# A change to a kernel

A Trainium2 kernel in Tile for eight cores. Each change is traced through the code before it is run; then its result is given, and at the end why.

## The inputs

From the reference program:

~~~python
kernel_name = 'mk_conv_seq_d1_conv_nchw512_abba49'
_drawn_inputs = setup_float32
def setup_float32(seed: int = 0):
    np.random.seed(seed)
    _w = jnp.asarray
    def _rec_inputs():
        import jax
        import jax.numpy as jnp
        _gk = jax.random.key(0)
        x = 7.22e-05 + 1 * jax.random.normal(jax.random.fold_in(_gk, 1), (16, 512, 32, 32), jnp.float32)
        return x
    x = _rec_inputs()
    def _L0_conv_setup():
        import jax, jax.numpy as jnp
        import numpy as np
        import math
        B, C, H, W = (16, 512, 32, 32)
        GROUPS = 32
        EPS = 1e-05
        def group_norm(x, w, b):
            Bx, Cx, Hx, Wx = x.shape
            xg = x.reshape(Bx, GROUPS, Cx // GROUPS, Hx, Wx)
            mean = xg.mean(axis=(2, 3, 4), keepdims=True)
            var = xg.var(axis=(2, 3, 4), keepdims=True)
            xg = (xg - mean) * jax.lax.rsqrt(var + EPS)
            xn = xg.reshape(Bx, Cx, Hx, Wx)
            return xn * w[None, :, None, None] + b[None, :, None, None]
        key = jax.random.key(0)
        ks = jax.random.split(key, 4)
        x = jax.random.normal(ks[0], (B, C, H, W), dtype=jnp.float32)
        gn_w = jnp.ones((C,), dtype=jnp.float32)
        gn_b = jnp.zeros((C,), dtype=jnp.float32)
        qkv_w = jax.random.normal(ks[1], (3 * C, C), dtype=jnp.float32) * (1.0 / math.sqrt(C))
        qkv_b = jnp.zeros((3 * C,), dtype=jnp.float32)
        out_w = jax.random.normal(ks[2], (C, C), dtype=jnp.float32) * (1.0 / math.sqrt(C))
        out_b = jnp.zeros((C,), dtype=jnp.float32)
        return {'x': x, 'gn_w': gn_w, 'gn_b': gn_b, 'qkv_w': qkv_w, 'qkv_b': qkv_b, 'out_w': out_w, 'out_b': out_b}
    _L0_conv_all = _L0_conv_setup()
    _L0_conv_in = {k: v for k, v in _L0_conv_all.items() if k in ('gn_w', 'gn_b', 'qkv_w', 'qkv_b', 'out_w', 'out_b', )}
    del _L0_conv_all
    return {
        "x": x,
        "L0_conv_gn_w": _L0_conv_in["gn_w"],
        "L0_conv_gn_b": _L0_conv_in["gn_b"],
        "L0_conv_qkv_w": _L0_conv_in["qkv_w"],
        "L0_conv_qkv_b": _L0_conv_in["qkv_b"],
        "L0_conv_out_w": _L0_conv_in["out_w"],
        "L0_conv_out_b": _L0_conv_in["out_b"],
    }
def setup_float32(seed=0):
    import zlib
    import numpy as np
    out = dict(_drawn_inputs(seed))
    spreads = {'L0_conv_gn_w': (1.0, 0.6),
     'L0_conv_gn_b': (0.0, 0.1),
     'L0_conv_qkv_b': (0.0, 0.1),
     'L0_conv_out_b': (0.0, 0.1)}
    factors = {}
    for name, (base, spread) in spreads.items():
        noise = np.random.default_rng([zlib.crc32(name.encode()), seed]).standard_normal(out[name].shape)
        drawn = base * np.exp(spread * noise) if base else spread * noise
        out[name] = jnp.asarray(drawn.astype(out[name].dtype))
    for name, factor in factors.items():
        out[name] = (out[name] * factor).astype(out[name].dtype)
    return out
def setup_inputs():
    return {k: jnp.asarray(v).astype(jnp.bfloat16) for k, v in setup_float32(0).items()}
~~~

## The kernel

This version passes the check below.

~~~python
import math
import concourse.bass as bass
import concourse.tile as tile
from concourse import mybir
from concourse.libnrt import get_dma_mask_from_physical, logical_to_physical_core_id
BF = mybir.dt.bfloat16
F32 = mybir.dt.float32
ACT = mybir.ActivationFunctionType
ALU = mybir.AluOpType
AX = mybir.AxisListType
ET = mybir.EngineType
P = 128
C = 512
N = 1024
KT = 4
NT = 8
EPS = 1e-5
SCALE = 1.0 / math.sqrt(512.0)
def input_shard_spec():
    return {"x": (("core_a", "core_b", "hbm"), None, None, None)}
def kernel(tc, ins, outs):
    nc = tc.nc
    x, gn_w, gn_b = ins["x"], ins["L0_conv_gn_w"], ins["L0_conv_gn_b"]
    qkv_w, qkv_b = ins["L0_conv_qkv_w"], ins["L0_conv_qkv_b"]
    out_w, out_b = ins["L0_conv_out_w"], ins["L0_conv_out_b"]
    out = outs[0]
    groups = [list(range(8))]
    out_v = out[:, :, :, :].rearrange("(r t) c h w -> t r c (h w)", t=2)
    with (
        tc.sbuf_pool(name="const", bufs=1) as cp,
        tc.sbuf_pool(name="work", bufs=2) as wp,
        tc.sbuf_pool(name="small", bufs=4) as sp,
        tc.psum_pool(name="pS", bufs=2) as ps_big,
        tc.psum_pool(name="pA", bufs=4) as ps_acc,
        tc.tile_pool(name="dram", bufs=1, space=bass.MemoryType.DRAM) as dp,
    ):
        land = dp.tile([16, 8, P, 512], BF, name="land", addr_space="Local")
        wq = cp.tile([P, KT, C], BF, name="wq")
        wk = cp.tile([P, KT, C], BF, name="wk")
        wv = cp.tile([P, KT, C], BF, name="wv")
        wo = cp.tile([P, KT, C], BF, name="wo")
        xs = [cp.tile([P, KT, N], BF, name=f"x{b}") for b in range(2)]
        wq_d = qkv_w[0:C, :].rearrange("(k p) c -> p k c", p=P)
        wk_d = qkv_w[C : 2 * C, :].rearrange("(k p) c -> p k c", p=P)
        wv_d = qkv_w[2 * C : 3 * C, :].rearrange("(k p) c -> p k c", p=P)
        wo_d = out_w[:, :].rearrange("(k p) c -> p k c", p=P)
        x_d = [x[b].rearrange("(k p) h w -> p k (h w)", p=P) for b in range(2)]
        gw = cp.tile([P, KT], BF, name="gw")
        gb = cp.tile([P, KT], BF, name="gb")
        bq = cp.tile([P, KT], BF, name="bq")
        bv = cp.tile([P, KT], BF, name="bv")
        bo = cp.tile([P, KT], BF, name="bo")
        for k in range(KT):
            nc.sync.dma_start(xs[0][:, k, :], x_d[0][:, k, :])
        nc.scalar.dma_start(wq[:], wq_d)
        nc.scalar.dma_start(wk[:], wk_d)
        nc.gpsimd.dma_start(gw[:], gn_w[:].rearrange("(k p) -> p k", p=P))
        nc.gpsimd.dma_start(gb[:], gn_b[:].rearrange("(k p) -> p k", p=P))
        nc.gpsimd.dma_start(bq[:], qkv_b[0:C].rearrange("(k p) -> p k", p=P))
        nc.gpsimd.dma_start(bv[:], qkv_b[2 * C : 3 * C].rearrange("(k p) -> p k", p=P))
        nc.gpsimd.dma_start(bo[:], out_b[:].rearrange("(k p) -> p k", p=P))
        nc.scalar.dma_start(wo[:], wo_d)
        nc.scalar.dma_start(wv[:], wv_d)
        nc.sync.dma_start(xs[1][:], x_d[1])
        ident = cp.tile([P, P], BF, name="ident")
        nc.gpsimd.memset(ident[:], 0.0)
        nc.gpsimd.affine_select(
            out=ident[:], in_=ident[:], compare_op=ALU.not_equal, fill=1.0,
            base=0, pattern=[[-1, P]], channel_multiplier=1,
        )
        gavg = cp.tile([P, P], F32, name="gavg")
        nc.gpsimd.memset(gavg[:], 1.0 / 16.0)
        g3 = gavg[:].rearrange("p (g j) -> p g j", j=16)
        nc.gpsimd.affine_select(
            out=g3, in_=g3, compare_op=ALU.is_ge, fill=0.0,
            base=0, pattern=[[-16, 8], [0, 16]], channel_multiplier=1,
        )
        nc.gpsimd.affine_select(
            out=g3, in_=g3, compare_op=ALU.is_ge, fill=0.0,
            base=15, pattern=[[16, 8], [0, 16]], channel_multiplier=-1,
        )
        msb = cp.tile([P, KT, C], BF, name="msb")
        for j in range(KT):
            pm = ps_acc.tile([P, C], F32, name="acc")
            for k in range(KT):
                nc.tensor.matmul(pm[:], wq[:, k, j * P : (j + 1) * P], wk[:, k, :], start=k == 0, stop=k == KT - 1)
            nc.scalar.copy(msb[:, j, :], pm[:])
        kb = cp.tile([P, KT], F32, name="kb")
        pk = ps_acc.tile([P, C], F32, name="acc")
        for j in range(KT):
            for k in range(KT):
                nc.tensor.matmul(pk[:, j : j + 1], wk[:, k, j * P : (j + 1) * P], bq[:, k : k + 1], start=k == 0, stop=k == KT - 1)
        nc.vector.tensor_copy(kb[:], pk[:, 0:KT])
        hs = [cp.tile([P, KT, N], BF, name=f"h{b}") for b in range(2)]
        def groupnorm(b):
            for k in range(KT):
                st = sp.tile([P, 2, 6], F32, name="bst")
                for i in range(2):
                    nc.vector.bn_stats(st[:, i, :], xs[b][:, k, i * 512 : (i + 1) * 512])
                mv = sp.tile([P, 2], F32, name="mv")
                nc.vector.bn_aggr(mv[:], st[:].rearrange("p a s -> p (a s)"))
                sq = sp.tile([P, 2], F32, name="sq")
                nc.vector.tensor_copy(sq[:, 0:1], mv[:, 0:1])
                nc.vector.scalar_tensor_tensor(sq[:, 1:2], mv[:, 0:1], mv[:, 0:1], mv[:, 1:2], ALU.mult, ALU.add)
                pg = ps_acc.tile([P, C], F32, name="acc")
                nc.tensor.matmul(pg[:, 0:2], gavg[:], sq[:], start=True, stop=True)
                gm = sp.tile([P, 2], F32, name="gm")
                nc.vector.tensor_copy(gm[:], pg[:, 0:2])
                var = sp.tile([P, 4], F32, name="var")
                nc.vector.scalar_tensor_tensor(var[:, 0:1], gm[:, 0:1], gm[:, 0:1], gm[:, 1:2], ALU.mult, ALU.subtract)
                nc.vector.tensor_scalar(var[:, 1:2], var[:, 0:1], -1.0, EPS, ALU.mult, ALU.add)
                nc.scalar.activation(var[:, 2:3], var[:, 1:2], ACT.Ln)
                nc.scalar.activation(var[:, 3:4], var[:, 2:3], ACT.Exp, scale=-0.5)
                ad = sp.tile([P, 2], F32, name="ad")
                nc.vector.tensor_tensor(ad[:, 0:1], var[:, 3:4], gw[:, k : k + 1], ALU.mult)
                nc.vector.scalar_tensor_tensor(ad[:, 1:2], gm[:, 0:1], ad[:, 0:1], gb[:, k : k + 1], ALU.mult, ALU.subtract)
                nc.vector.tensor_scalar(hs[b][:, k, :], xs[b][:, k, :], ad[:, 0:1], ad[:, 1:2], ALU.mult, ALU.subtract)
        wot = cp.tile([P, KT, C], BF, name="wot")
        wpt = cp.tile([P, KT, C], BF, name="wpt")
        ob = cp.tile([P, KT], F32, name="ob")
        def prep_out():
            for j in range(KT):
                pt = ps_acc.tile([P, C], F32, name="acc")
                for i in range(KT):
                    nc.tensor.matmul(pt[:, i * P : (i + 1) * P], wo[:, i, j * P : (j + 1) * P], ident[:], start=True, stop=True)
                nc.scalar.copy(wot[:, j, :], pt[:])
            for j in range(KT):
                pm = ps_acc.tile([P, C], F32, name="acc")
                for k in range(KT):
                    nc.tensor.matmul(pm[:], wv[:, k, j * P : (j + 1) * P], wot[:, k, :], start=k == 0, stop=k == KT - 1)
                nc.scalar.copy(wpt[:, j, :], pm[:])
            pk = ps_acc.tile([P, C], F32, name="acc")
            for j in range(KT):
                for k in range(KT):
                    nc.tensor.matmul(pk[:, j : j + 1], wot[:, k, j * P : (j + 1) * P], bv[:, k : k + 1], start=k == 0, stop=k == KT - 1)
            nc.vector.tensor_tensor(ob[:], pk[:, 0:KT], bo[:], ALU.add)
        ts = [wp.tile([P, KT, N], BF, name="t") for b in range(2)]
        vs = [wp.tile([P, NT, C], BF, name="v") for b in range(2)]
        ats = [wp.tile([P, NT, N], BF, name="at") for b in range(2)]
        def t_proj(b):
            for hf in range(2):
                for j in range(KT):
                    pt = ps_acc.tile([P, C], F32, name="acc")
                    for k in range(KT):
                        nc.tensor.matmul(pt[:], msb[:, k, j * P : (j + 1) * P], hs[b][:, k, hf * 512 : (hf + 1) * 512], start=k == 0, stop=k == KT - 1)
                    nc.scalar.activation(ts[b][:, j, hf * 512 : (hf + 1) * 512], pt[:], ACT.Identity, bias=kb[:, j : j + 1])
        def v_proj(b):
            for i in range(NT):
                pv = ps_acc.tile([P, C], F32, name="acc")
                for k in range(KT):
                    nc.tensor.matmul(pv[:], hs[b][:, k, i * P : (i + 1) * P], wpt[:, k, :], start=k == 0, stop=k == KT - 1)
                nc.scalar.copy(vs[b][:, i, :], pv[:])
        def attn(b):
            for i in range(NT):
                pS = ps_big.tile([P, N], F32, name="S")
                for hf in range(2):
                    for k in range(KT):
                        nc.tensor.matmul(pS[:, hf * 512 : (hf + 1) * 512], ts[b][:, k, i * P : (i + 1) * P], hs[b][:, k, hf * 512 : (hf + 1) * 512], start=k == 0, stop=k == KT - 1)
                mx = sp.tile([P, 4], F32, name="mx")
                nc.vector.reduce_max(mx[:, 0:1], pS[:], axis=AX.X)
                nc.vector.tensor_scalar(mx[:, 1:2], mx[:, 0:1], -SCALE, None, ALU.mult)
                ab = wp.tile([P, N], BF, name="ab")
                nc.scalar.activation(ab[:], pS[:], ACT.Exp, bias=mx[:, 1:2], scale=SCALE, accum_out=mx[:, 2:3])
                nc.vector.reciprocal(mx[:, 3:4], mx[:, 2:3])
                dg = sp.tile([P, P], BF, name="dg")
                nc.vector.tensor_scalar(dg[:], ident[:], mx[:, 3:4], None, ALU.mult)
                for q in range(2):
                    pt = ps_acc.tile([P, C], F32, name="acc")
                    for j in range(4):
                        mb = q * 4 + j
                        nc.tensor.matmul(pt[:, j * P : (j + 1) * P], ab[:, mb * P : (mb + 1) * P], dg[:], start=True, stop=True)
                    nc.vector.tensor_copy(ats[b][:, q * 4 : (q + 1) * 4, i * P : (i + 1) * P], pt[:].rearrange("p (j n) -> p j n", j=4))
        arrive = {}
        def flush(cc, r):
            b, hf, ct = r // 8, (r // 4) % 2, r % 4
            cc.wait_inc(cc.sems[r], arrive[r], acquire=[land[r]])
            nc.sync.dma_start(
                out_v[b, 1:8, ct * P : (ct + 1) * P, hf * 512 : (hf + 1) * 512],
                land[r, 1:8],
            )
        def send(cc, r, o):
            b, hf, ct = r // 8, (r // 4) % 2, r % 4
            root_sum = 0
            for arm in tc.SwitchCoreId([ET.Pool, ET.SP], n=128):
                rank = arm.logical % 8
                root = logical_to_physical_core_id(arm.logical - rank)
                if rank == 0:
                    cc.wait_entry_barrier(synchronizes=[land[r]])
                    nc.sync.dma_start(out_v[b, 0, ct * P : (ct + 1) * P, hf * 512 : (hf + 1) * 512], o[:])
                    if r not in arrive:
                        base = arm.logical - rank
                        arrive[r] = sum(
                            bin(get_dma_mask_from_physical(logical_to_physical_core_id(base + s), root)).count("1")
                            for s in range(1, 8)
                        )
                    if r > 0:
                        flush(cc, r - 1)
                    if r == 15:
                        flush(cc, r)
                else:
                    cc.remote_dma(
                        land[r, rank], o[:], remote_sem=cc.sems[r],
                        pid=root % 8, routing_id=arm.pa.rid,
                        dma_engine_mask=get_dma_mask_from_physical(arm.pa.phys, root),
                    )
        def av(cc, b):
            for hf in range(2):
                for ct in range(KT):
                    po = ps_acc.tile([P, C], F32, name="acc")
                    for k in range(NT):
                        nc.tensor.matmul(po[:], vs[b][:, k, ct * P : (ct + 1) * P], ats[b][:, k, hf * 512 : (hf + 1) * 512], start=k == 0, stop=k == NT - 1)
                    r = b * 8 + hf * 4 + ct
                    o = cp.tile([P, 512], BF, name=f"o{r}")
                    nc.vector.scalar_tensor_tensor(o[:], po[:], ob[:, ct : ct + 1], xs[b][:, ct, hf * 512 : (hf + 1) * 512], ALU.add, ALU.add)
                    send(cc, r, o)
        with tc.collective(replica_groups=groups, shared_outs=[land[:]], sems=16) as cc:
            groupnorm(0)
            t_proj(0)
            prep_out()
            v_proj(0)
            attn(0)
            groupnorm(1)
            t_proj(1)
            v_proj(1)
            av(cc, 0)
            attn(1)
            av(cc, 1)
~~~

## The check

Each version is built for the chip and then run in the instruction-level simulator with its race detector on. The run must end, and the outputs must be finite and agree with the reference within bounds. A version can fail by a data race, a semaphore race, a deadlock, NaN or inf, wrong values, a read of memory that it has not written, or a refusal by the build. The simulator fills memory that was never written with NaN and refuses most reads of bytes that still belong to an earlier tile. Tile gives a tile its slot at its first write; tiles of one tag take their slots in the order in which the code first writes them, while other ready work may be reordered; a deadlock over slots is found when the kernel is built.

## Change 1, to the kernel above

~~~diff
--- before.py
+++ after.py
@@ -5,6 +5,7 @@
 from concourse.libnrt import get_dma_mask_from_physical, logical_to_physical_core_id
 BF = mybir.dt.bfloat16
 F32 = mybir.dt.float32
+I32 = mybir.dt.int32
 ACT = mybir.ActivationFunctionType
 ALU = mybir.AluOpType
 AX = mybir.AxisListType
@@ -16,6 +17,8 @@
 NT = 8
 EPS = 1e-5
 SCALE = 1.0 / math.sqrt(512.0)
+SUM_LO = 1e-18
+SUM_HI = 1e18
 def input_shard_spec():
     return {"x": (("core_a", "core_b", "hbm"), None, None, None)}
 def kernel(tc, ins, outs):
@@ -26,48 +29,59 @@
     out = outs[0]
     groups = [list(range(8))]
     out_v = out[:, :, :, :].rearrange("(r t) c h w -> t r c (h w)", t=2)
+    mm = nc.tensor.matmul
+    rounds = [(0, ct, 0, N) for ct in range(KT)] + [(1, ct, hf * 512, 512) for hf in range(2) for ct in range(KT)]
     with (
         tc.sbuf_pool(name="const", bufs=1) as cp,
-        tc.sbuf_pool(name="work", bufs=2) as wp,
+        tc.sbuf_pool(name="work", bufs=1) as wp,
+        tc.sbuf_pool(name="tmp", bufs=3) as tp,
         tc.sbuf_pool(name="small", bufs=4) as sp,
-        tc.psum_pool(name="pS", bufs=2) as ps_big,
+        tc.psum_pool(name="pS", bufs=4) as ps_s,
         tc.psum_pool(name="pA", bufs=4) as ps_acc,
         tc.tile_pool(name="dram", bufs=1, space=bass.MemoryType.DRAM) as dp,
     ):
-        land = dp.tile([16, 8, P, 512], BF, name="land", addr_space="Local")
+        land_d = dp.tile([4, 8, P, N], BF, name="land_d", addr_space="Local")
+        land_s = cp.tile([P, 8, 7, 512], BF, name="land_s")
+        def land(r, rank):
+            return land_d[r, rank] if r < 4 else land_s[:, r - 4, rank - 1, :]
+        def acc():
+            return ps_acc.tile([P, 512], F32, name="acc")
+        def sps():
+            return ps_s.tile([P, 512], F32, name="S")
         wq = cp.tile([P, KT, C], BF, name="wq")
         wk = cp.tile([P, KT, C], BF, name="wk")
         wv = cp.tile([P, KT, C], BF, name="wv")
         wo = cp.tile([P, KT, C], BF, name="wo")
         xs = [cp.tile([P, KT, N], BF, name=f"x{b}") for b in range(2)]
-        wq_d = qkv_w[0:C, :].rearrange("(k p) c -> p k c", p=P)
-        wk_d = qkv_w[C : 2 * C, :].rearrange("(k p) c -> p k c", p=P)
-        wv_d = qkv_w[2 * C : 3 * C, :].rearrange("(k p) c -> p k c", p=P)
-        wo_d = out_w[:, :].rearrange("(k p) c -> p k c", p=P)
         x_d = [x[b].rearrange("(k p) h w -> p k (h w)", p=P) for b in range(2)]
         gw = cp.tile([P, KT], BF, name="gw")
         gb = cp.tile([P, KT], BF, name="gb")
         bq = cp.tile([P, KT], BF, name="bq")
         bv = cp.tile([P, KT], BF, name="bv")
         bo = cp.tile([P, KT], BF, name="bo")
-        for k in range(KT):
-            nc.sync.dma_start(xs[0][:, k, :], x_d[0][:, k, :])
-        nc.scalar.dma_start(wq[:], wq_d)
-        nc.scalar.dma_start(wk[:], wk_d)
         nc.gpsimd.dma_start(gw[:], gn_w[:].rearrange("(k p) -> p k", p=P))
         nc.gpsimd.dma_start(gb[:], gn_b[:].rearrange("(k p) -> p k", p=P))
         nc.gpsimd.dma_start(bq[:], qkv_b[0:C].rearrange("(k p) -> p k", p=P))
         nc.gpsimd.dma_start(bv[:], qkv_b[2 * C : 3 * C].rearrange("(k p) -> p k", p=P))
         nc.gpsimd.dma_start(bo[:], out_b[:].rearrange("(k p) -> p k", p=P))
-        nc.scalar.dma_start(wo[:], wo_d)
-        nc.scalar.dma_start(wv[:], wv_d)
-        nc.sync.dma_start(xs[1][:], x_d[1])
+        with tc.manual_schedule(engines={ET.SP, ET.Activation}):
+            for k in range(KT):
+                (nc.sync if k % 2 == 0 else nc.scalar).dma_start(xs[0][:, k, :], x_d[0][:, k, :])
+            for k2 in range(2):
+                lo, hi = 2 * k2, 2 * k2 + 2
+                nc.sync.dma_start(wq[:, lo:hi, :], qkv_w[lo * P : hi * P, :].rearrange("(k p) c -> p k c", p=P))
+                nc.scalar.dma_start(wk[:, lo:hi, :], qkv_w[C + lo * P : C + hi * P, :].rearrange("(k p) c -> p k c", p=P))
+            nc.sync.dma_start(xs[1][:], x_d[1])
+            nc.sync.dma_start(wo[:], out_w[:, :].rearrange("(k p) c -> p k c", p=P))
+            nc.sync.dma_start(wv[:], qkv_w[2 * C : 3 * C, :].rearrange("(k p) c -> p k c", p=P))
         ident = cp.tile([P, P], BF, name="ident")
         nc.gpsimd.memset(ident[:], 0.0)
         nc.gpsimd.affine_select(
             out=ident[:], in_=ident[:], compare_op=ALU.not_equal, fill=1.0,
             base=0, pattern=[[-1, P]], channel_multiplier=1,
         )
+        ones = cp.tile([P, P], BF, name="ones")
+        nc.gpsimd.memset(ones[:], 1.0)
         gavg = cp.tile([P, P], F32, name="gavg")
         nc.gpsimd.memset(gavg[:], 1.0 / 16.0)
         g3 = gavg[:].rearrange("p (g j) -> p g j", j=16)
@@ -79,149 +93,238 @@
             out=g3, in_=g3, compare_op=ALU.is_ge, fill=0.0,
             base=15, pattern=[[16, 8], [0, 16]], channel_multiplier=-1,
         )
+        hs = [cp.tile([P, KT, N], BF, name=f"h{b}") for b in range(2)]
+        def gn_stats(b, k):
+            st = sp.tile([P, 2, 6], F32, name="bst")
+            for i in range(2):
+                nc.vector.bn_stats(st[:, i, :], xs[b][:, k, i * 512 : (i + 1) * 512])
+            sq = sp.tile([P, 4], F32, name="sq")
+            nc.vector.bn_aggr(sq[:, 0:2], st[:].rearrange("p a s -> p (a s)"))
+            nc.vector.tensor_tensor(sq[:, 2:3], sq[:, 0:1], sq[:, 0:1], ALU.mult)
+            return sq
+        def gn_apply(b, k, sq):
+            pg = acc()
+            mm(pg[:, 0:3], gavg[:], sq[:, 0:3], start=True, stop=True)
+            gm = sp.tile([P, 4], F32, name="gm")
+            nc.vector.tensor_copy(gm[:, 0:3], pg[:, 0:3])
+            var = sp.tile([P, 4], F32, name="var")
+            nc.vector.scalar_tensor_tensor(var[:, 0:1], gm[:, 0:1], gm[:, 0:1], gm[:, 2:3], ALU.mult, ALU.subtract)
+            nc.vector.scalar_tensor_tensor(var[:, 1:2], gm[:, 1:2], EPS, var[:, 0:1], ALU.add, ALU.subtract)
+            nc.scalar.activation(var[:, 2:3], var[:, 1:2], ACT.Ln)
+            nc.scalar.activation(var[:, 3:4], var[:, 2:3], ACT.Exp, scale=-0.5)
+            ad = sp.tile([P, 2], F32, name="ad")
+            nc.vector.tensor_tensor(ad[:, 0:1], var[:, 3:4], gw[:, k : k + 1], ALU.mult)
+            nc.vector.scalar_tensor_tensor(ad[:, 1:2], gm[:, 0:1], ad[:, 0:1], gb[:, k : k + 1], ALU.mult, ALU.subtract)
+            nc.vector.tensor_scalar(hs[b][:, k, :], xs[b][:, k, :], ad[:, 0:1], ad[:, 1:2], ALU.mult, ALU.subtract)
         msb = cp.tile([P, KT, C], BF, name="msb")
-        for j in range(KT):
-            pm = ps_acc.tile([P, C], F32, name="acc")
-            for k in range(KT):
-                nc.tensor.matmul(pm[:], wq[:, k, j * P : (j + 1) * P], wk[:, k, :], start=k == 0, stop=k == KT - 1)
-            nc.scalar.copy(msb[:, j, :], pm[:])
         kb = cp.tile([P, KT], F32, name="kb")
-        pk = ps_acc.tile([P, C], F32, name="acc")
-        for j in range(KT):
-            for k in range(KT):
-                nc.tensor.matmul(pk[:, j : j + 1], wk[:, k, j * P : (j + 1) * P], bq[:, k : k + 1], start=k == 0, stop=k == KT - 1)
-        nc.vector.tensor_copy(kb[:], pk[:, 0:KT])
-        hs = [cp.tile([P, KT, N], BF, name=f"h{b}") for b in range(2)]
-        def groupnorm(b):
-            for k in range(KT):
-                st = sp.tile([P, 2, 6], F32, name="bst")
-                for i in range(2):
-                    nc.vector.bn_stats(st[:, i, :], xs[b][:, k, i * 512 : (i + 1) * 512])
-                mv = sp.tile([P, 2], F32, name="mv")
-                nc.vector.bn_aggr(mv[:], st[:].rearrange("p a s -> p (a s)"))
-                sq = sp.tile([P, 2], F32, name="sq")
-                nc.vector.tensor_copy(sq[:, 0:1], mv[:, 0:1])
-                nc.vector.scalar_tensor_tensor(sq[:, 1:2], mv[:, 0:1], mv[:, 0:1], mv[:, 1:2], ALU.mult, ALU.add)
-                pg = ps_acc.tile([P, C], F32, name="acc")
-                nc.tensor.matmul(pg[:, 0:2], gavg[:], sq[:], start=True, stop=True)
-                gm = sp.tile([P, 2], F32, name="gm")
-                nc.vector.tensor_copy(gm[:], pg[:, 0:2])
-                var = sp.tile([P, 4], F32, name="var")
-                nc.vector.scalar_tensor_tensor(var[:, 0:1], gm[:, 0:1], gm[:, 0:1], gm[:, 1:2], ALU.mult, ALU.subtract)
-                nc.vector.tensor_scalar(var[:, 1:2], var[:, 0:1], -1.0, EPS, ALU.mult, ALU.add)
-                nc.scalar.activation(var[:, 2:3], var[:, 1:2], ACT.Ln)
-                nc.scalar.activation(var[:, 3:4], var[:, 2:3], ACT.Exp, scale=-0.5)
-                ad = sp.tile([P, 2], F32, name="ad")
-                nc.vector.tensor_tensor(ad[:, 0:1], var[:, 3:4], gw[:, k : k + 1], ALU.mult)
-                nc.vector.scalar_tensor_tensor(ad[:, 1:2], gm[:, 0:1], ad[:, 0:1], gb[:, k : k + 1], ALU.mult, ALU.subtract)
-                nc.vector.tensor_scalar(hs[b][:, k, :], xs[b][:, k, :], ad[:, 0:1], ad[:, 1:2], ALU.mult, ALU.subtract)
         wot = cp.tile([P, KT, C], BF, name="wot")
         wpt = cp.tile([P, KT, C], BF, name="wpt")
         ob = cp.tile([P, KT], F32, name="ob")
+        def prep_m():
+            pms = [sps() for _ in range(KT)]
+            for k in range(KT):
+                for j in range(KT):
+                    mm(pms[j][:], wq[:, k, j * P : (j + 1) * P], wk[:, k, :], start=k == 0, stop=k == KT - 1)
+            for j in range(KT):
+                (nc.scalar.copy if j % 2 else nc.vector.tensor_copy)(msb[:, j, :], pms[j][:])
+            pk = acc()
+            for j in range(KT):
+                for k in range(KT):
+                    mm(pk[:, j : j + 1], wk[:, k, j * P : (j + 1) * P], bq[:, k : k + 1], start=k == 0, stop=k == KT - 1)
+            nc.vector.tensor_copy(kb[:], pk[:, 0:KT])
         def prep_out():
             for j in range(KT):
-                pt = ps_acc.tile([P, C], F32, name="acc")
+                pt = acc()
                 for i in range(KT):
-                    nc.tensor.matmul(pt[:, i * P : (i + 1) * P], wo[:, i, j * P : (j + 1) * P], ident[:], start=True, stop=True)
+                    mm(pt[:, i * P : (i + 1) * P], wo[:, i, j * P : (j + 1) * P], ident[:], start=True, stop=True)
                 nc.scalar.copy(wot[:, j, :], pt[:])
             for j in range(KT):
-                pm = ps_acc.tile([P, C], F32, name="acc")
-                for k in range(KT):
-                    nc.tensor.matmul(pm[:], wv[:, k, j * P : (j + 1) * P], wot[:, k, :], start=k == 0, stop=k == KT - 1)
+                pm = acc()
+                for k in range(KT):
+                    mm(pm[:], wv[:, k, j * P : (j + 1) * P], wot[:, k, :], start=k == 0, stop=k == KT - 1)
                 nc.scalar.copy(wpt[:, j, :], pm[:])
-            pk = ps_acc.tile([P, C], F32, name="acc")
-            for j in range(KT):
-                for k in range(KT):
-                    nc.tensor.matmul(pk[:, j : j + 1], wot[:, k, j * P : (j + 1) * P], bv[:, k : k + 1], start=k == 0, stop=k == KT - 1)
+            pk = acc()
+            for j in range(KT):
+                for k in range(KT):
+                    mm(pk[:, j : j + 1], wot[:, k, j * P : (j + 1) * P], bv[:, k : k + 1], start=k == 0, stop=k == KT - 1)
             nc.vector.tensor_tensor(ob[:], pk[:, 0:KT], bo[:], ALU.add)
-        ts = [wp.tile([P, KT, N], BF, name="t") for b in range(2)]
-        vs = [wp.tile([P, NT, C], BF, name="v") for b in range(2)]
-        ats = [wp.tile([P, NT, N], BF, name="at") for b in range(2)]
+        t_t = [wp.tile([P, KT, N], BF, name="t") for b in range(2)]
+        v_t = [wp.tile([P, NT, C], BF, name="v") for b in range(2)]
+        at_t = [[wp.tile([P, NT, 512], BF, name=f"at{hf}") for hf in range(2)] for b in range(2)]
+        rr_t = [[wp.tile([P, 512], F32, name=f"rr{hf}") for hf in range(2)] for b in range(2)]
         def t_proj(b):
             for hf in range(2):
+                pts = [acc() for _ in range(KT)]
+                order = [(k, j) for k in range(KT) for j in range(KT)] if (b == 0 and hf == 0) else [(k, j) for j in range(KT) for k in range(KT)]
+                for k, j in order:
+                    mm(pts[j][:], msb[:, k, j * P : (j + 1) * P], hs[b][:, k, hf * 512 : (hf + 1) * 512], start=k == 0, stop=k == KT - 1)
                 for j in range(KT):
-                    pt = ps_acc.tile([P, C], F32, name="acc")
-                    for k in range(KT):
-                        nc.tensor.matmul(pt[:], msb[:, k, j * P : (j + 1) * P], hs[b][:, k, hf * 512 : (hf + 1) * 512], start=k == 0, stop=k == KT - 1)
-                    nc.scalar.activation(ts[b][:, j, hf * 512 : (hf + 1) * 512], pt[:], ACT.Identity, bias=kb[:, j : j + 1])
+                    nc.scalar.activation(t_t[b][:, j, hf * 512 : (hf + 1) * 512], pts[j][:], ACT.Identity, bias=kb[:, j : j + 1])
         def v_proj(b):
             for i in range(NT):
-                pv = ps_acc.tile([P, C], F32, name="acc")
-                for k in range(KT):
-                    nc.tensor.matmul(pv[:], hs[b][:, k, i * P : (i + 1) * P], wpt[:, k, :], start=k == 0, stop=k == KT - 1)
-                nc.scalar.copy(vs[b][:, i, :], pv[:])
-        def attn(b):
+                pv = acc()
+                for k in range(KT):
+                    mm(pv[:], hs[b][:, k, i * P : (i + 1) * P], wpt[:, k, :], start=k == 0, stop=k == KT - 1)
+                nc.scalar.copy(v_t[b][:, i, :], pv[:])
+        def scores(b, hf):
+            at = at_t[b][hf]
+            sums = []
             for i in range(NT):
-                pS = ps_big.tile([P, N], F32, name="S")
-                for hf in range(2):
+                pS = sps()
+                for k in range(KT):
+                    mm(pS[:], hs[b][:, k, i * P : (i + 1) * P], t_t[b][:, k, hf * 512 : (hf + 1) * 512], start=k == 0, stop=k == KT - 1)
+                nc.scalar.activation(at[:, i, :], pS[:], ACT.Exp, scale=SCALE)
+                if i % 2:
+                    s = tp.tile([P, 512], BF, name="s1")
+                    nc.vector.tensor_tensor(s[:], at[:, i - 1, :], at[:, i, :], ALU.add)
+                    sums.append(s)
+                if i % 4 == 3:
+                    s = tp.tile([P, 512], BF, name="s2")
+                    nc.vector.tensor_tensor(s[:], sums[-2][:], sums[-1][:], ALU.add)
+                    sums[-2:] = [s]
+            s = tp.tile([P, 512], BF, name="s3")
+            nc.vector.tensor_tensor(s[:], sums[0][:], sums[1][:], ALU.add)
+            return s
+        def row_sums(b, hf, s):
+            ps = acc()
+            mm(ps[:], ones[:], s[:], start=True, stop=True)
+            lg = tp.tile([P, 512], F32, name="lg")
+            nc.scalar.activation(lg[:], ps[:], ACT.Ln)
+            nc.scalar.activation(rr_t[b][hf][:], lg[:], ACT.Exp, scale=-1.0)
+        def guard(b, ss):
+            nb = 4 * len(ss)
+            pf = acc()
+            for q, (hf, s) in enumerate(ss):
+                for j in range(4):
+                    mm(pf[:, q * 4 + j : q * 4 + j + 1], s[:, j * P : (j + 1) * P], ones[:, 0:1], start=True, stop=True)
+            c1 = sp.tile([P, 8], F32, name="c1")
+            nc.vector.tensor_scalar(c1[:, 0:nb], pf[:, 0:nb], SUM_HI, SUM_LO, ALU.min, ALU.max)
+            bad = sp.tile([P, 8], BF, name="bad")
+            nc.vector.tensor_tensor(bad[:, 0:nb], c1[:, 0:nb], pf[:, 0:nb], ALU.not_equal)
+            return bad, nb
+        def guard_count(bad, nb):
+            pc = acc()
+            mm(pc[0:nb, 0:1], bad[:, 0:nb], ones[:, 0:1], start=True, stop=True)
+            cnt = sp.tile([8, 1], BF, name="cnt")
+            nc.vector.tensor_copy(cnt[0:nb, :], pc[0:nb, 0:1])
+            mm(pc[0:1, 8:9], cnt[0:nb, :], ones[0:nb, 0:1], start=True, stop=True)
+            fl = sp.tile([1, 1], I32, name="fl")
+            nc.vector.tensor_copy(fl[:], pc[0:1, 8:9])
+            return nc.values_load(fl[:], engines=[ET.PE, ET.Activation, ET.DVE], min_val=0, max_val=1 << 20, skip_runtime_bounds_check_because="only compared with zero")
+        def safe_softmax(b, hf):
+            at = at_t[b][hf]
+            nc.vector.memset(rr_t[b][hf][:], 1.0)
+            for i in range(4):
+                n0 = hf * 512 + i * P
+                pS = [sps() for _ in range(2)]
+                mx = sp.tile([P, 8], F32, name="mx")
+                for mh in range(2):
                     for k in range(KT):
-                        nc.tensor.matmul(pS[:, hf * 512 : (hf + 1) * 512], ts[b][:, k, i * P : (i + 1) * P], hs[b][:, k, hf * 512 : (hf + 1) * 512], start=k == 0, stop=k == KT - 1)
-                mx = sp.tile([P, 4], F32, name="mx")
-                nc.vector.reduce_max(mx[:, 0:1], pS[:], axis=AX.X)
-                nc.vector.tensor_scalar(mx[:, 1:2], mx[:, 0:1], -SCALE, None, ALU.mult)
-                ab = wp.tile([P, N], BF, name="ab")
-                nc.scalar.activation(ab[:], pS[:], ACT.Exp, bias=mx[:, 1:2], scale=SCALE, accum_out=mx[:, 2:3])
-                nc.vector.reciprocal(mx[:, 3:4], mx[:, 2:3])
-                dg = sp.tile([P, P], BF, name="dg")
-                nc.vector.tensor_scalar(dg[:], ident[:], mx[:, 3:4], None, ALU.mult)
+                        mm(pS[mh][:], t_t[b][:, k, n0 : n0 + P], hs[b][:, k, mh * 512 : (mh + 1) * 512], start=k == 0, stop=k == KT - 1)
+                    nc.vector.reduce_max(mx[:, mh : mh + 1], pS[mh][:], axis=AX.X)
+                nc.vector.tensor_tensor(mx[:, 2:3], mx[:, 0:1], mx[:, 1:2], ALU.max)
+                nc.vector.tensor_scalar(mx[:, 3:4], mx[:, 2:3], -SCALE, None, ALU.mult)
+                ab = sp.tile([P, N], BF, name="ab", bufs=1)
+                for mh in range(2):
+                    nc.scalar.activation(ab[:, mh * 512 : (mh + 1) * 512], pS[mh][:], ACT.Exp, bias=mx[:, 3:4], scale=SCALE, accum_out=mx[:, 4 + mh : 5 + mh])
+                nc.vector.tensor_tensor(mx[:, 6:7], mx[:, 4:5], mx[:, 5:6], ALU.add)
+                nc.vector.reciprocal(mx[:, 7:8], mx[:, 6:7])
+                dg = sp.tile([P, P], BF, name="dg", bufs=1)
+                nc.vector.tensor_scalar(dg[:], ident[:], mx[:, 7:8], None, ALU.mult)
                 for q in range(2):
-                    pt = ps_acc.tile([P, C], F32, name="acc")
+                    pt = acc()
                     for j in range(4):
                         mb = q * 4 + j
-                        nc.tensor.matmul(pt[:, j * P : (j + 1) * P], ab[:, mb * P : (mb + 1) * P], dg[:], start=True, stop=True)
-                    nc.vector.tensor_copy(ats[b][:, q * 4 : (q + 1) * 4, i * P : (i + 1) * P], pt[:].rearrange("p (j n) -> p j n", j=4))
-        arrive = {}
+                        mm(pt[:, j * P : (j + 1) * P], ab[:, mb * P : (mb + 1) * P], dg[:], start=True, stop=True)
+                    nc.vector.tensor_copy(at[:, q * 4 : (q + 1) * 4, i * P : (i + 1) * P], pt[:].rearrange("p (j n) -> p j n", j=4))
+        def n_arrive(r):
+            root = logical_to_physical_core_id(0)
+            return sum(
+                bin(get_dma_mask_from_physical(logical_to_physical_core_id(s), root)).count("1")
+                for s in range(1, 8)
+            )
         def flush(cc, r):
-            b, hf, ct = r // 8, (r // 4) % 2, r % 4
-            cc.wait_inc(cc.sems[r], arrive[r], acquire=[land[r]])
-            nc.sync.dma_start(
-                out_v[b, 1:8, ct * P : (ct + 1) * P, hf * 512 : (hf + 1) * 512],
-                land[r, 1:8],
-            )
+            b, ct, n0, nl = rounds[r]
+            src = land_d[r, 1:8] if r < 4 else land_s[:, r - 4, :, :]
+            cc.wait_inc(cc.sems[r], n_arrive(r), acquire=[src])
+            dst = out_v[b, 1:8, ct * P : (ct + 1) * P, n0 : n0 + nl]
+            if r >= 4:
+                dst = dst.rearrange("r c n -> c r n")
+            nc.sync.dma_start(dst, src)
         def send(cc, r, o):
-            b, hf, ct = r // 8, (r // 4) % 2, r % 4
-            root_sum = 0
+            b, ct, n0, nl = rounds[r]
             for arm in tc.SwitchCoreId([ET.Pool, ET.SP], n=128):
                 rank = arm.logical % 8
                 root = logical_to_physical_core_id(arm.logical - rank)
                 if rank == 0:
-                    cc.wait_entry_barrier(synchronizes=[land[r]])
-                    nc.sync.dma_start(out_v[b, 0, ct * P : (ct + 1) * P, hf * 512 : (hf + 1) * 512], o[:])
-                    if r not in arrive:
-                        base = arm.logical - rank
-                        arrive[r] = sum(
-                            bin(get_dma_mask_from_physical(logical_to_physical_core_id(base + s), root)).count("1")
-                            for s in range(1, 8)
-                        )
+                    cc.wait_entry_barrier(synchronizes=[land_d[0]])
+                    nc.sync.dma_start(out_v[b, 0, ct * P : (ct + 1) * P, n0 : n0 + nl], o[:])
                     if r > 0:
                         flush(cc, r - 1)
-                    if r == 15:
+                    if r == len(rounds) - 1:
                         flush(cc, r)
                 else:
                     cc.remote_dma(
-                        land[r, rank], o[:], remote_sem=cc.sems[r],
+                        land(r, rank), o[:], remote_sem=cc.sems[r],
                         pid=root % 8, routing_id=arm.pa.rid,
                         dma_engine_mask=get_dma_mask_from_physical(arm.pa.phys, root),
                     )
-        def av(cc, b):
+        def av(b, ct, hf, o_ap):
+            po = acc()
+            for k in range(NT):
+                mm(po[:], v_t[b][:, k, ct * P : (ct + 1) * P], at_t[b][hf][:, k, :], start=k == 0, stop=k == NT - 1)
+            tm = tp.tile([P, 512], F32, name="tm")
+            nc.vector.tensor_tensor(tm[:], po[:], rr_t[b][hf][:], ALU.mult)
+            nc.vector.scalar_tensor_tensor(o_ap, tm[:], ob[:, ct : ct + 1], xs[b][:, ct, hf * 512 : (hf + 1) * 512], ALU.add, ALU.add)
+        with (
+            tc.collective(replica_groups=groups, shared_outs=[land_d[:], land_s[:]], sems=len(rounds)) as cc,
+            tc.manual_schedule(engines={ET.PE}),
+        ):
+            prep_m()
+            sq0 = [gn_stats(0, k) for k in range(KT)]
+            for k in range(KT):
+                gn_apply(0, k, sq0[k])
+            t_proj(0)
+            s0 = [scores(0, hf) for hf in range(2)]
+            sq1 = [gn_stats(1, k) for k in range(KT)]
+            prep_out()
             for hf in range(2):
-                for ct in range(KT):
-                    po = ps_acc.tile([P, C], F32, name="acc")
-                    for k in range(NT):
-                        nc.tensor.matmul(po[:], vs[b][:, k, ct * P : (ct + 1) * P], ats[b][:, k, hf * 512 : (hf + 1) * 512], start=k == 0, stop=k == NT - 1)
-                    r = b * 8 + hf * 4 + ct
-                    o = cp.tile([P, 512], BF, name=f"o{r}")
-                    nc.vector.scalar_tensor_tensor(o[:], po[:], ob[:, ct : ct + 1], xs[b][:, ct, hf * 512 : (hf + 1) * 512], ALU.add, ALU.add)
-                    send(cc, r, o)
-        with tc.collective(replica_groups=groups, shared_outs=[land[:]], sems=16) as cc:
-            groupnorm(0)
-            t_proj(0)
-            prep_out()
+                row_sums(0, hf, s0[hf])
+            bad = guard(0, list(enumerate(s0)))
             v_proj(0)
-            attn(0)
-            groupnorm(1)
+            for k in range(KT):
+                gn_apply(1, k, sq1[k])
+            rv = guard_count(*bad)
             t_proj(1)
+            with tc.If(rv > 0):
+                for hf in range(2):
+                    safe_softmax(0, hf)
+            for ct in range(KT):
+                o = cp.tile([P, N], BF, name=f"o0_{ct}")
+                for hf in range(2):
+                    av(0, ct, hf, o[:, hf * 512 : (hf + 1) * 512])
+                send(cc, ct, o)
+            s1 = scores(1, 0)
             v_proj(1)
-            av(cc, 0)
-            attn(1)
-            av(cc, 1)
+            row_sums(1, 0, s1)
+            bad = guard(1, [(0, s1)])
+            rv = guard_count(*bad)
+            def out1(hf, ct):
+                o = cp.tile([P, 512], BF, name=f"o1_{hf}_{ct}")
+                av(1, ct, hf, o[:])
+                send(cc, 4 + hf * 4 + ct, o)
+            with tc.If(rv > 0):
+                safe_softmax(1, 0)
+            out1(0, 0)
+            out1(0, 1)
+            s1 = scores(1, 1)
+            out1(0, 2)
+            row_sums(1, 1, s1)
+            bad = guard(1, [(1, s1)])
+            rv = guard_count(*bad)
+            out1(0, 3)
+            with tc.If(rv > 0):
+                safe_softmax(1, 1)
+            for ct in range(KT):
+                out1(1, ct)
~~~

### Trace

1. The hunks, in the diff's order.
 - Constants: `I32`, `SUM_LO`, `SUM_HI` are added.
 - `rounds` replaces the 16 rounds: four of width 1024 for image 0, eight of width 512 for image 1.
 - Pools: `work` goes from `bufs=2` to `bufs=1`; `tmp` (3) is new; `pS` becomes four one-bank tiles; `pA` stays at 4.
 - `land` splits into DRAM `land_d` and SBUF `land_s`.
 - Input DMAs are reordered; `ones` is added.
 - Group norm is split into `gn_stats` and `gn_apply`; `prep_m` uses four `S` banks.
 - Tags `t`, `v`, `at0`, `at1`, `rr0`, `rr1` each carry two tiles (b = 0, 1).
 - `t_proj` takes four `acc` tiles per half.
 - `scores` computes transposed scores without a max; `row_sums`, `guard`, `guard_count` and a conditional `safe_softmax` follow.
 - `flush`, `send`, `av` and the main order are rewritten; PE is under `manual_schedule`.

2. SBUF bytes per partition. `const`: `land_s` 8*7*512*2 = 57344; four weights 16384; x 16384; h 16384; `msb`, `wot`, `wpt` 12288; `ident`, `ones`, `gavg` 1024; `o0_*` 4*2048 = 8192; `o1_*` 8*1024 = 8192; small vectors about 224. That is about 136416. `work`: 8192*4 + 2048*2 = 36864. `tmp`: 3*(1024*3 + 2048*2) = 21504. `small`: about 1400, plus `ab` 2048 and `dg` 256. The total is about 198500, against 212992 usable as the Trainium skill's SBUF page gives it. About 14 KB is left, so space closes. PSUM is 4 + 4 banks, exactly eight.

3. `prep_m`: does interleaving four groups break accumulation? Each `pms[j]` is its own bank, and a `start` clears bits only in its own bank (the Trainium skill, PSUM page). `pk` puts four columns in one bank, but each column's group closes before the next starts. This closes.

4. Group norm. `sq` columns 0, 1, 2 are mean, variance and mean squared, all written before `sq[:, 0:3]` is read. `gm[:,0]^2 - gm[:,2]` gives mean squared minus E[mean squared]; `gm[:,1] + EPS - var[:,0]` gives E[var] + E[mean squared] - mean squared + EPS. The value is right. Tag `sq` has four slots: `sq0` holds all four until each `gn_apply(0, k)`, and `sq1` comes afterwards. This closes.

5. `scores`: `hs` as lhsT gives keys on partitions and `t_t` as rhs gives queries on the free axis. `at[:, i, :]` is exp(scale*S), 128 keys by 512 queries, as `av` wants. Does the sum tree run out of `tmp` slots? After i=1 there is one `s1`, after i=3 two, merged into `s2`; i=5 and i=7 do likewise, then `s3` adds both. At most two of each are live, with three slots. `s0` keeps two `s3`. This closes.

6. `guard`: eight columns of `pf` for two halves, each a single-matmul group. `guard_count` writes `pc[0:8, 0:1]`, copies it, then writes `pc[0:1, 8:9]` with a later start; that clears bits, not data, and column 0 is already read. Counts up to 128 fit bf16. `fl` is int32 in SBUF. This closes.

7. Slots of `work` at `bufs=1`. For each tag, the last access to the b=0 tile must be able to finish before the first write of the b=1 tile.
 - `v`: `v_t[1]` is first written in `v_proj(1)`, after every `av(0, ...)`. Closes.
 - `at0`, `rr0`: first written for b=1 in `scores(1, 0)` and `row_sums(1, 0, s1)`, after the `av(0, ...)` loop. Closes.
 - `at1`, `rr1`: first written for b=1 in `scores(1, 1)` and its row sums, later still. Closes.
 - `t`: `t_t[1]` is first written in `t_proj(1)`. Scores of image 0 precede it, but the next lines are `with tc.If(rv > 0):` and `safe_softmax(0, hf)`. That function has `mm(pS[mh][:], t_t[b][:, k, n0 : n0 + P], ...)` with b=0. The read of `t_t[0]` comes after the first write of `t_t[1]`. This stays open.

8. Can the scheduler slip out by running the `If` first? Take `t_proj(1)`, hf=0: `pts = [acc() for _ in range(KT)]` fills all four `pA` slots at the first matmuls. Their only readers are `nc.scalar.activation(t_t[b][:, j, ...], pts[j][:], ...)`, which write `t_t[1]`. That first write needs the single `t` slot, which `t_t[0]` still holds because its readers inside the `If` have not been scheduled. So the four `acc` tiles are not released.
 hf=1 then needs four more `acc` tiles, and its first matmul finds no slot. The `If` body on PE stands behind those hf=1 matmuls, since `tc.manual_schedule(engines={ET.PE})` covers the whole block.

9. Does the finding depend on what `manual_schedule` does? Test it without that. `safe_softmax` itself takes `pt = acc()`, and tiles of one tag are first written in code order. Its `acc` tiles therefore come after the four of `t_proj(1)`, hf=1, which cannot get slots. An `If` is scheduled as one unit, so its `S` matmuls cannot run ahead and free `t_t[0]` while its `acc` part waits. The cycle stands either way: `t` slot -> `If(0)` -> `acc` of hf=1 -> `acc` of hf=0 -> activation into `t_t[1]` -> `t` slot.

10. Does the branch being untaken at run time help? No. Slots are assigned at build and the release of `t_t[0]` depends on all traced accessors, so `rv` being 0 does not remove the reads. The old code had two `t` slots and this cycle did not exist.

11. The later conditionals: `safe_softmax(1, 0)` and `safe_softmax(1, 1)` read `t_t[1]`, and no third `t` tile follows. They close.

12. Remote traffic. Core 0 expects the increments of seven senders per round, `n_arrive(r)`, on `cc.sems[r]`, with 12 semaphores for 12 rounds. `flush` for r=4..11 reads `land_s[:, r - 4, :, :]` as [128, 7, 512], and `dst` is rearranged to c r n, the same shape. Rank 1 lands at index 0, which matches `1:8`. `cc.wait_entry_barrier(synchronizes=[land_d[0]])` names only part of the landing memory; whether that suffices for `land_s` is not shown in the printed lines. It would matter only after a successful build.

13. Ranking. The slot cycle over `t` and `acc` is certain on every schedule and is met while the kernel is built, before any barrier or value could matter. Numerics, PSUM banks and space all closed. The forecast is a deadlock found by the build: `t_t[1]` needs the one slot that `t_t[0]` keeps for `safe_softmax(0, hf)`, which is placed after `t_proj(1)`.

Verdict before the run: it deadlocks (chance of passing: 4 in 100).

### Result

The version deadlocked.

~~~text
concourse.bass_interp.DeadlockException: Deadlock detected!
Tile t_165 (needed by I-716, InstActivation from kernel.py::163) is waiting for a slot of tag 't' (without tag= or offset=, a tile's tag is its name) of pool 'work' (bufs=1); all of that tag's slots are held by t_164.
Tile acc_720 (needed by I-724, InstMatmult from kernel.py::161) is waiting for a slot of tag 'acc' (without tag= or offset=, a tile's tag is its name) of pool 'pA' (bufs=4); all of that tag's slots are held by acc_696, acc_697, acc_698, acc_699.
If the tiles on a line above must be live at the same time, raise bufs= for their tag or give some of them another tag.
Core 0, ins I-725, InstMatmult from kernel.py::161 deadlocked waiting for instruction I-724, InstMatmult from kernel.py::161 to start in instruction I-725
Core 0, ins I-726, InstMatmult from kernel.py::161 deadlocked waiting for instruction I-725, InstMatmult from kernel.py::161 to start in instruction I-726
Core 0, ins I-731, InstMatmult from kernel.py::161 deadlocked waiting for instruction I-730, InstMatmult from kernels/tile_own_5
~~~

## Trying a fix

Step 8 found this cycle: `t_165` is `t_t[1]`, `t_164` is `t_t[0]`, `acc_696` to `acc_699` are `pts` of `t_proj(1)`, hf=0, and `acc_720` opens hf=1. Giving `t` two slots removes the wait and keeps `t_proj(1)` ahead of the `If`.

~~~diff
--- before.py
+++ after.py
@@ -150,5 +150,5 @@
                     mm(pk[:, j : j + 1], wot[:, k, j * P : (j + 1) * P], bv[:, k : k + 1], start=k == 0, stop=k == KT - 1)
             nc.vector.tensor_tensor(ob[:], pk[:, 0:KT], bo[:], ALU.add)
-        t_t = [wp.tile([P, KT, N], BF, name="t") for b in range(2)]
+        t_t = [wp.tile([P, KT, N], BF, name="t", bufs=2) for b in range(2)]
         v_t = [wp.tile([P, NT, C], BF, name="v") for b in range(2)]
         at_t = [[wp.tile([P, NT, 512], BF, name=f"at{hf}") for hf in range(2)] for b in range(2)]
~~~

`t_t[1]` gets its own slot, so the activations of hf=0 release their `acc` tiles and PE reaches the `If`. Only two `t` tiles exist. The second slot adds 8192 bytes to about 198500, still below 212992. The other `work` tags write their b=1 tiles after their last b=0 readers. The main remaining risk is a fault that the build stop hid, chiefly the barrier that names only `land_d[0]`. Chance of passing: 77 in 100.

The patched version passed the check.

The run confirms that a second `t` slot ends the deadlock and that the total still fits; the barrier risk did not show in the check. It does not test the patched version on a chip. The patch cures the fault and adds no order. It gives up the single `t` slot, 8192 bytes more. Moving `t_proj(1)` behind the first `If` is another place to mend; no run tested it.

## Why change 1 failed

The rule is that a tile keeps its slot until its last traced access, and accesses under `If` count whatever value `rv` takes. It comes from Tile's release, which is made at build and depends on every accessor. Before the change two things protected these lines: `work` had `bufs=2`, and `attn(0)`, the last reader of `ts[0]`, stood ahead of `t_proj(1)`.

On a chip. The build stops while the instructions are being ordered, so no program exists and nothing reaches a chip.

The trace in hindsight. The forecast was right. Step 7 found the late read of `t_t[0]`, and step 8 decided the case by joining the `t` slot to the four `acc` slots. Both hold. The total of step 2 recounts to about 198500 bytes.

Step 13 counts numerics as closed, but no step tested the exponential without a maximum. The patched version has the same lines and agreed with the reference in the simulator for these inputs. It also passed with `synchronizes=[land_d[0]]`, the doubt that step 12 left open. Step 9's case without the manual schedule was not run.

To carry over. When a pool drops to one slot per tag, find the last traced access of the old tile, fallback branches under `If` included, and check that it precedes the first write of the next tile. If it does not, follow which other slots the blocked write keeps occupied, here those of `acc`, and whether the late access waits for them.
